# A change to a kernel

A Trainium2 kernel in raw Bass. Each change is traced through the code before it is run; then its result is given, and at the end why.

## The inputs

From the reference program:

~~~python
kernel_name = 'mk_flamingo_gated_d1_seqx_r4_39e51c'
~~~

The reference program's inputs, by name, type and shape:

~~~text
x: float32 [8, 256, 512]
ctx_2048: float32 [8, 256, 512]
g_xattn: float32 [1]
g_ffn: float32 [1]
L0_xattn_ssm_kernel: float32 [32, 512]
L0_xattn_D: float32 [32]
L0_ffn_gate_w: float32 [16, 512]
L0_ffn_w1: float32 [16, 352, 512]
L0_ffn_w2: float32 [16, 512, 352]
L0_ffn_w3: float32 [16, 352, 512]
L0_ffn_sw1: float32 [704, 512]
L0_ffn_sw2: float32 [512, 704]
L0_ffn_sw3: float32 [704, 512]
~~~

## The kernel

This version passes the check below. Parts that the changes do not touch are left out, as marked.

~~~python
# ... lines 1 to 4 stand in the diff
F32R = mybir.dt.float32r
BF16 = mybir.dt.bfloat16
I32 = mybir.dt.int32
U32 = mybir.dt.uint32
ALU = mybir.AluOpType
ACT = mybir.ActivationFunctionType
AX = mybir.AxisListType
P = 128
BATCH, HEADS, HD, L = 8, 32, 8, 512
ROWS = BATCH * HEADS * HD
TILES = ROWS // P
BLOCKS = L // P
# ... lines 17 to 22 left out
EXPERTS, INTER = 16, 352
SHARED = 2
W13 = BLOCKS * 2 * INTER
ICH = (INTER + P - 1) // P
IPAD = ICH * P
# ... lines 28 to 35 stand in the diff
STAGE = SHARED * WROW // TILES
EPS = 1e-5
# ... lines 38 to 43 stand in the diff
    def __add__(self, k):
        return At(self.b + k, self.a, self.i, self.n)
    def __sub__(self, k):
        return self + (-k)
    def __mul__(self, k):
        return At(self.b * k, self.a * k, self.i, self.n)
    def half(self):
        assert self.a % 2 == 0
        return At(self.b // 2, self.a // 2, self.i, self.n)
    @property
    def odd(self):
        assert self.a % 2 == 0
        return self.b % 2
    def within(self, low, high):
        ends = {low <= self.b < high, low <= self.b + self.a * (self.n - 1) < high}
        assert len(ends) == 1
        return ends.pop()
    @property
    def v(self):
        return self.b if self.i is None else self.i * self.a + self.b
def wait(eng, sem, count):
    count = count if isinstance(count, At) else At(count)
    if count.i is None and count.b <= 0:
        return
    assert count.b > 0
    eng.wait_ge(sem, count.v)
def view(ap, offset, dims):
    return bass.AP(ap.tensor, ap.offset + offset, [list(ap.ap[0])] + dims)
def program(nc, x, ctx_ext, conv_rows, conv_d, gates, gate_w, weights, out):
    ctx = ExitStack()
    with ctx:
        def sem(name):
            return ctx.enter_context(nc.semaphore(name))
        def sem2(name):
            return [sem(name + "0"), sem(name + "1")]
        def sb(name, shape, dt=F32, stack=ctx):
            return stack.enter_context(nc.sbuf_tensor(name, shape, dt))
# ... lines 81 to 92 stand in the diff
        bank = [ctx.enter_context(nc.psum_tensor(f"bank{n}", [P, 512], F32)) for n in range(8)]
        ps_conv = [[bank[0], bank[1]], [bank[2], bank[3]]]
        ps_o, ps_q, ps_t, ps_gate = bank[4], bank[5], bank[6], bank[7]
        ps_h, ps_ht, ps_y = [[bank[0], bank[1]], [bank[4], bank[5]]], bank[2], [bank[3], bank[7]]
        ps_rank, ps_total, ps_table = bank[4], bank[5], bank[7]
# ... lines 98 to 112 stand in the diff
        stage = sb2("stage", [P, STAGE], F32, one)
        toep_hi, toep_lo = sb2("toep_hi", [P, 2 * L], F32R, one), sb2("toep_lo", [P, 2 * L], F32R, one)
        tT = sb2("tT", [P, L], F32, one)
        t1 = sb2("t1", [P, L], F32, one)
        x2 = sb2("x2", [P, L], F32, one)
# ... lines 118 to 125 left out
        xn = sb2("xn", [P, L], F32, one)
        q = sb2("q", [P, BLOCKS * GROUPS * EXT], F32, one)
        prod = sb2("prod", [P, PRODROWS * P], F32, one)
        krow = sb("krow", [HEADS, 640], F32, one)
# ... lines 130 to 136 stand in the diff
        hT_hi = sb2("hT_hi", [P, IPAD], F32R)
        hT_lo = sb2("hT_lo", [P, IPAD], F32R)
        ys = sb2("ys", [P, L])
        w_hi = [sb("w_hi0", [P, WROW], F32R)]
        w_lo = [sb("w_lo0", [P, WROW], F32R)]
        route = ExitStack()
        io = sb("io", [P, P], F32, route)
        iob = sb("iob", [P, P], BF16, route)
        upper = sb("upper", [P, P], BF16, route)
        ones = sb("ones", [P, P], BF16, route)
# ... lines 147 to 166 left out
        field = sb("field", [P, 2 * TILES, FIELDS, SLOTS], BF16, route)
# ... lines 168 to 176 left out
        raw = sb("raw", [P, 2 * WROW])
        gates_in = sem("gates_in")
        consts_in, kpad_in, kpad_ok, kpad_out = sem("consts_in"), sem("kpad_in"), sem("kpad_ok"), sem("kpad_out")
        setup_dve, setup_pool, gate_tanh = sem("setup_dve"), sem("setup_pool"), sem("gate_tanh")
# ... lines 181 to 185 left out
        conv_ok, prod_ok, summed = sem("conv_ok"), sem("prod_ok"), sem("summed")
        x2_ok, stat2, std2, rstd2, t_ok = sem("x2_ok"), sem("stat2"), sem("std2"), sem("rstd2"), sem("t_ok")
        t_turned, tT_ok, gate_ok, logits_ok = sem("t_turned"), sem("tT_ok"), sem("gate_ok"), sem("logits_ok")
        shi_ok, slo_ok = sem("shi_ok"), sem("slo_ok")
        x2_out, t_out, tT_out = sem2("x2_out"), sem2("t_out"), sem2("tT_out")
# ... lines 191 to 206 stand in the diff
            for t in range(3):
                turn(At(t))
            n = (TILES - 4) // 2
            with eng.Fori(0, n) as i:
# ... lines 211 to 244 stand in the diff
            wait(eng, kvl2_ok, t)
            wait(eng, ctx_in[p], (t.half() + 1) * 16)
            g, hb = BLOCKS * 2, HD * BATCH
            eng.tensor_tensor(view(kv[:], 0, [[PAIRS * BATCH, g], [hb, 4], [1, hb]]),
# ... lines 249 to 251 left out
            eng.tensor_tensor(view(kv[:], 4 * hb, [[PAIRS * BATCH, g], [1, hb // 2]]),
                              view(cx[p][:], 0, [[EXT * BATCH, g], [1, hb // 2]]),
                              view(cx[p][:], hb // 2, [[EXT * BATCH, g], [1, hb // 2]]),
                              ALU.mult).then_inc(kv_ok, 1)
        def split_toep(eng, t):
# ... lines 257 to 274 stand in the diff
        def field_of(n_):
            return view(field[:], n_ * SLOTS, [[FIELDS * SLOTS, NK], [1, SLOTS]])
        @block.sync
        def _(sp):
# ... lines 279 to 307 left out
            for t in (At(0), At(1)):
                load(t, "xr")
# ... lines 310 to 316 stand in the diff
            def turn(t):
                first, ahead = t.within(0, 1), not t.within(TILES - 2, TILES)
# ... lines 319 to 337 left out
            with sp.Fori(0, n) as i:
                turn(At(1, 2, i, n))
# ... lines 340 to 370 stand in the diff
                for n_ in pieces:
# ... lines 372 to 408 stand in the diff
                act.activation(sd1[t.odd][:, 0:1], mv1[t.odd][:, 1:2], ACT.Sqrt, bias=small[:, 0:1]).then_inc(std1, 1)
            def std_x2(t):
                wait(act, stat2, (t + 1) * 2)
                act.activation(sd2[t.odd][:, 0:1], mv2[t.odd][:, 1:2], ACT.Sqrt, bias=small[:, 0:1]).then_inc(std2, 1)
            def norm_x(t):
# ... lines 414 to 416 left out
                act.activation(xn[p][:], xt[p][:], ACT.Identity, bias=mv1[p][:, 2:3],
                               scale=sd1[p][:, 1:2]).then_inc(xn_ok, 1)
# ... lines 419 to 457 left out
            def turn(t):
# ... lines 459 to 466 left out
                if not t.within(TILES - 1, TILES):
                    std_x(t + 1)
                    norm_x(t + 1)
                    q_copy(t + 1)
# ... lines 471 to 544 stand in the diff
            def stats(src, st, mv, ok, t):
                p = t.odd
                dve.bn_stats(st[p][:], src[p][:]).then_inc(ok, 1)
# ... lines 548 to 611 left out
            dve.memset(prod[0][:], 0.0).then_inc(setup_dve, 1)
            scale_x(At(0))
            dve.memset(prod[1][:], 0.0).then_inc(setup_dve, 1)
# ... lines 615 to 621 stand in the diff
                if not first:
                    residual(t - 1)
                if not first and not t.within(1, 2):
# ... lines 625 to 631 left out
                if not last:
                    scale_x(t + 1)
# ... lines 634 to 645 stand in the diff
            dve.wait_ge(slo_ok, TILES)
            dve.wait_ge(conv_ok, 8 * TILES)
# ... lines 648 to 690 stand in the diff
                ins.then_inc(rt, 1)
# ... lines 692 to 842 left out
            def tables():
# ... lines 844 to 854 left out
                did(dve.tensor_tensor(tab[:, 2, :], tab[:, 2, :], tab[:, 0, :], ALU.add))
                did(dve.tensor_tensor(sf[:, :, 2], tab[:, 3, :], tab[:, 4, :], ALU.add))
                chain()
# ... lines 858 to 864 stand in the diff
                    dve.wait_ge(r_const, 1)
                    dve.memset(texp[:, 0:1], -1.0).then_inc(rt, 1)
                    count[0] += 1
                    did(dve.tensor_scalar(tcmp[:, 0, 0:T_], io[:, 0:T_], float(P), None, ALU.mult))
                    pick_experts(range(T_))
                if u == 2:
                    masks()
                if u == 4:
                    rows_of_experts()
                if u == 5:
                    tiles_of_experts()
                if u == 6:
                    slots()
                if u == 7:
                    softmax_weights()
                if u == 8:
                    tiles_of_choices()
                    places(0)
                if u == 9:
                    places(1)
                    places(2)
                if u == 10:
                    places(3)
                if u == 11:
                    expert_of_tiles()
                if u == 12:
                    halves_of_tiles()
                if u == 13:
                    experts_behind()
                if u == 14:
# ... lines 895 to 901 stand in the diff
            def turn_rows(src, dst, ok):
                for c in range(BLOCKS):
                    last = pe.transpose(dst[:, c * P:(c + 1) * P], src[:, c * P:(c + 1) * P], ident[:])
                last.then_inc(ok, 1)
# ... lines 906 to 949 left out
            def turn(t):
# ... lines 951 to 963 left out
                if not last:
                    turn_q(t + 1)
                sum_rows(t, 2)
# ... lines 967 to 1046 stand in the diff
                        mm = pe.matmul(ps_table[:, 0:FIELDS * SLOTS], place[:, k, :],
# ... lines 1048 to 1054 stand in the diff
                      allow_small_or_imprecise_dtypes=True).then_inc(setup_pool, 1)
            pool.wait_ge(setup_pool, 1)
            pool.tensor_scalar(ident[:], slot_info[:, 0:P].bitcast(F32), 0.0, None, ALU.is_equal).then_inc(setup_pool, 1)
# ... lines 1058 to 1084 left out
            pool.iota(io[:], [[1, P]], base=0, channel_multiplier=0,
                      allow_small_or_imprecise_dtypes=True).then_inc(setup_pool, 1)
            pool.iota(place[:, 0, :], [[1, P]], base=0, channel_multiplier=-1,
                      allow_small_or_imprecise_dtypes=True).then_inc(setup_pool, 1)
            pool.iota(trow[:], [[0, 2], [1, TILES]], base=0, channel_multiplier=0,
                      allow_small_or_imprecise_dtypes=True).then_inc(setup_pool, 1)
# ... lines 1091 to 1157 stand in the diff
    from concourse.bass_utils import run_bass_kernel_spmd as run
    def a(name):
# ... lines 1160 to 1164 left out
    def up(w1, w3):
        w = np.stack([w1, w3], 1).reshape(-1, 2, INTER, BLOCKS, P)
        return w.transpose(0, 4, 3, 1, 2).reshape(-1, P, W13)
    def down(w2):
        w = np.zeros((w2.shape[0], IPAD, L), w2.dtype)
        w[:, :INTER] = w2.transpose(0, 2, 1)
        return w.reshape(-1, ICH, P, L).transpose(0, 2, 1, 3).reshape(-1, P, W2)
    sw1, sw3 = (a("L0_ffn_" + n).reshape(SHARED, INTER, L) for n in ("sw1", "sw3"))
    sw2 = a("L0_ffn_sw2").reshape(L, SHARED, INTER).transpose(1, 0, 2)
    routed = np.concatenate([up(a("L0_ffn_w1"), a("L0_ffn_w3")), down(a("L0_ffn_w2"))], 2)
    shared = np.concatenate([up(sw1, sw3), down(sw2)], 2)
    shared = shared.transpose(1, 0, 2).reshape(P, TILES, STAGE).transpose(1, 0, 2).reshape(SHARED * P, WROW)
# ... lines 1177 to 1188 left out
    aps = [nc.dram_tensor(k, v.shape, mybir.dt.from_np(v.dtype), kind="ExternalInput").ap() for k, v in arrays.items()]
    aps.append(nc.dram_tensor("out_0", (ROWS, L), F32, kind="ExternalOutput").ap())
# ... lines 1191 to 1193 left out
~~~

## The check

Each version is built for the chip and then run in the instruction-level simulator with its race detector on. The run must end, and the outputs must be finite and agree with the reference within bounds. A version can fail by a data race, a semaphore race, a deadlock, NaN or inf, wrong values, a read of memory that it has not written, or a refusal by the build. The simulator fills memory that was never written with NaN and refuses most reads of bytes that still belong to an earlier tile.

## Change 1, to the kernel above

~~~diff
--- before.py
+++ after.py
@@ -1,4 +1,5 @@
 from contextlib import ExitStack
+from dataclasses import dataclass
 import concourse.bass as bass
 from concourse import mybir
 F32 = mybir.dt.float32
@@ -28,8 +29,6 @@
 W2 = ICH * L
 WROW = W13 + W2
 HALF = W13 // 2
-W2_DVE = W13 + (ICH - 1) * L
-UNITS2 = SHARED * TILES
 SLOT_TILES = (2 * ROWS + EXPERTS * (P - 1)) // P
 SLOTS = SLOT_TILES + 1
 KV_DVE = 1280
@@ -38,6 +37,34 @@
 SKIP = 1 << 20
 INFO = 6
 FIELDS = 6
+LEAD = 9
+EVERY = 6
+@dataclass(frozen=True)
+class Unit:
+    n: int
+    routed: bool
+    i: int
+    half: int
+    o: int
+    @property
+    def last(self):
+        return self.routed or self.half == SHARED - 1
+def phase_two():
+    order, rest = [(False, j) for j in range(LEAD)], list(range(LEAD, TILES))
+    for s in range(SLOT_TILES):
+        order.append((True, s))
+        if s % EVERY == EVERY - 1 and rest:
+            order.append((False, rest.pop(0)))
+    assert not rest
+    units = []
+    for o, (routed, i) in enumerate(order):
+        for half in range(1 if routed else SHARED):
+            units.append(Unit(len(units), routed, i, half, o))
+    return order, units
+ORDER, UNITS = phase_two()
+FIRST_R = next(u.n for u in UNITS if u.routed)
+N_UNITS = len(UNITS)
+ROUTED_AT = {u.i: u.n for u in UNITS if u.routed}
 class At:
     def __init__(self, b, a=0, i=None, n=1):
         self.a, self.b, self.i, self.n = (a, b, i, n) if i is not None else (0, b, None, 1)
@@ -81,12 +108,10 @@
         def sb2(name, shape, dt=F32, stack=ctx):
             return [sb(name + "0", shape, dt, stack), sb(name + "1", shape, dt, stack)]
         kpad = nc.dram_tensor("kpad", (HEADS, 640), F32, kind="Internal").ap()
-        x2_rows = nc.dram_tensor("x2_rows", (ROWS, L), F32, kind="Internal").ap()
         t_rows = nc.dram_tensor("t_rows", (ROWS, L), F32, kind="Internal").ap()
         tT_rows = nc.dram_tensor("tT_rows", (ROWS, L), F32, kind="Internal").ap()
         toeplitz = bass.AP(kpad.tensor, 0, [[2 * 640, TILES], [1, P], [640, 2], [1, L]])
         x_t = x.rearrange("(t p) l -> t p l", p=P)
-        x2_t = x2_rows.rearrange("(t p) l -> t p l", p=P)
         t_t = t_rows.rearrange("(t p) l -> t p l", p=P)
         tT_t = tT_rows.rearrange("(t p) l -> t p l", p=P)
         out_t = out.rearrange("(t p) l -> t p l", p=P)
@@ -98,15 +123,14 @@
         ident = sb("ident", [P, P])
         small = sb("small", [P, 8])
         gts = sb("gts", [P, 2])
-        ahop, hop, phop = sb("ahop", [P, 7]), sb("hop", [P, 2]), sb("phop", [P, 5])
+        hop = sb("hop", [P, 2])
         gw = sb("gw", [P, BLOCKS * EXPERTS])
         shared_hi = sb("shared_hi", [P, SHARED * WROW], F32R)
         shared_lo = sb("shared_lo", [P, SHARED * WROW], F32R)
         logits = sb("logits", [P, TILES * EXPERTS])
         slot_info = sb("slot_info", [P, 3 * SLOTS], I32)
         tile_info = sb("tile_info", [P, INFO * SLOTS], I32)
-        gat_i = sb2("gat_i", [P, 3], I32)
-        sca_i = sb2("sca_i", [P, 3], I32)
+        own_row = sb("own_row", [P, TILES], I32)
         one = ExitStack()
         cx = sb2("cx", [P, BLOCKS * GROUPS * EXT], F32, one)
         toep = sb2("toep", [P, 2 * L], F32, one)
@@ -130,7 +154,6 @@
         drow = sb("drow", [HEADS, 1], F32, one)
         one.close()
         tn = sb2("tn", [P, L])
-        x2in = sb2("x2in", [P, L])
         tT_hi = sb2("tT_hi", [P, L], F32R)
         tT_lo = sb2("tT_lo", [P, L], F32R)
         hid = sb2("hid", [P, IPAD])
@@ -191,16 +214,15 @@
         rt, r_const, r_exp, r_count, r_table = sem("rt"), sem("r_const"), sem("r_exp"), sem("r_count"), sem("r_table")
         r_both, r_tiles, r_places, r_weights = sem("r_both"), sem("r_tiles"), sem("r_places"), sem("r_weights")
         r_fields, r_done = sem("r_fields"), sem("r_done")
-        tn_in, x2_in, row_in = sem2("tn_in"), sem2("x2_in"), sem2("row_in")
+        tn_in = sem2("tn_in")
         tile_turned, tTh_ok, tTl_ok = sem("tile_turned"), sem("tTh_ok"), sem("tTl_ok")
         up_ok, silu_ok, hid_ok = sem("up_ok"), sem("silu_ok"), sem("hid_ok")
         hid_turned, hTh_ok, hTl_ok, down_ok = sem("hid_turned"), sem("hTh_ok"), sem("hTl_ok"), sem("down_ok")
-        y_ok, yr_ok, out_ok = sem("y_ok"), sem("yr_ok"), sem2("out_ok")
+        y_ok = sem("y_ok")
         raw_in = [sem2("rawA_in"), sem2("rawB_in"), sem2("rawC_in")]
-        hi2_ok, lo2_ok = sem("hi2_ok"), sem("lo2_ok")
         hi_ok = [sem("hiA_ok"), sem("hiB_ok"), sem("hiC_ok")]
         lo_ok = [sem("loA_ok"), sem("loB_ok"), sem("loC_ok")]
-        gidx_ok, sidx_ok, added, hid_zero = sem("gidx_ok"), sem("sidx_ok"), sem2("added"), sem("hid_zero")
+        added, hid_zero = sem2("added"), sem("hid_zero")
         PIECE = [(0, HALF), (HALF, W13), (W13, WROW)]
         block = ctx.enter_context(nc.Block())
         def pairs(eng, turn):
@@ -211,34 +233,37 @@
                 for o in (3, 4):
                     turn(At(o, 2, i, n))
             turn(At(TILES - 1))
-        LOOP2 = (16, 3)
-        LOOP3 = (6, 19)
-        LAST = SLOT_TILES + 3
         FREE_H = 8
-        def steps(eng, step, after=lambda u: None):
-            for u in range(-1, LOOP2[0]):
-                step(At(u))
-                after(u)
-            with eng.Fori(0, LOOP2[1]) as i:
-                for o in range(4):
-                    step(At(LOOP2[0] + o, 4, i, LOOP2[1]))
-            for u in range(LOOP2[0] + 4 * LOOP2[1], UNITS2 + LOOP3[0]):
-                step(At(u))
-            with eng.Fori(0, LOOP3[1]) as i:
-                for o in range(2):
-                    step(At(UNITS2 + LOOP3[0] + o, 2, i, LOOP3[1]))
-            for u in range(UNITS2 + LOOP3[0] + 2 * LOOP3[1], UNITS2 + LAST):
-                step(At(u))
-        def shared(u):
-            return u.within(0, UNITS2)
-        def routed(u):
-            return u.within(UNITS2, UNITS2 + SLOT_TILES)
-        def tile_of(u):
-            return u.half() if shared(u) else u - TILES
+        def unit(n):
+            return UNITS[n] if 0 <= n < N_UNITS else None
+        def fills_at(n):
+            u, out = unit(n), []
+            if n == 0:
+                out.append(2)
+            if u and u.last:
+                out.append(u.o + 3)
+            return [o for o in out if o < len(ORDER)]
+        def prepares_at(n):
+            u = unit(n)
+            out = [1] if n == 0 else [u.o + 2] if u and u.last else []
+            return [o for o in out if o < len(ORDER)]
+        def split_up_at(n):
+            u = unit(n)
+            if n == FIRST_R - 1:
+                return 0
+            return u.i + 1 if u and u.routed and u.i + 1 < SLOT_TILES else None
+        def split_down_at(n):
+            u = unit(n - 1)
+            return u.i if u and u.routed else None
+        def done_at(n):
+            u = unit(n - 3)
+            return u.o if u and u.last else None
+        def last_unit(o):
+            return max((u.n for u in UNITS if u.o == o), default=-1)
         def half_of(eng, s):
-            return eng.value_load(tile_info[0:1, bass.ds(s.v * INFO + 2, 1)], min_val=0, max_val=WROW)
+            return eng.value_load(tile_info[0:1, s * INFO + 2:s * INFO + 3], min_val=0, max_val=WROW)
         def wait_raw(eng, n, s):
-            wait(eng, raw_in[n][(s - 1).odd], ((s + 1).half()) * 16 if not (s - 1).odd else (s.half() + 1) * 16)
+            eng.wait_ge(raw_in[n][(s - 1) % 2], 16 * ((s + 1) // 2 if s % 2 else s // 2 + 1))
         def form(eng, t):
             p = t.odd
             wait(eng, kvl_ok, t)
@@ -257,18 +282,10 @@
             p = t.odd
             wait(eng, toeph_ok, t + 1)
             eng.tensor_tensor(toep_lo[p][:], toep[p][:], toep_hi[p][:].bitcast(F32), ALU.subtract).then_inc(toepl_ok, 1)
-        def h_bank(u):
-            return ps_h[1 if u.within(FREE_H, UNITS2 + LAST) and u.odd else 0]
-        def y_bank(u):
-            return ps_y[0 if shared(u) else u.odd]
-        def turned_at(u):
-            if shared(u) and not u.odd:
-                return [u.half() + 1]
-            if u.within(UNITS2 - 1, UNITS2):
-                return [At(TILES + 1)]
-            if routed(u) and routed(u + 2):
-                return [tile_of(u + 2)]
-            return []
+        def h_bank(n):
+            return ps_h[1 if n >= FREE_H and n % 2 else 0]
+        def y_bank(o):
+            return ps_y[0 if o < LEAD else o % 2]
         R_PICK = 2 + 2 * TILES
         R_EXP = R_PICK + 7
         NK = 2 * TILES
@@ -310,7 +327,7 @@
                 load(t, "stage")
             def store(t, which):
                 p = t.odd
-                to, src, ready, done = {"x2": (x2_t, x2, x2_ok, x2_out), "t": (t_t, t1, t_ok, t_out),
+                to, src, ready, done = {"x2": (out_t, x2, x2_ok, x2_out), "t": (t_t, t1, t_ok, t_out),
                                         "tT": (tT_t, tT, tT_ok, tT_out)}[which]
                 wait(sp, ready, t + 1)
                 sp.dma_start(to[bass.ds(t.v, 1)].rearrange("x p c -> (x p) c"), src[p][:]).then_inc(done[p], 16)
@@ -340,31 +357,25 @@
                 turn(At(2, 2, i, n))
             for t in range(TILES - 3, TILES - 1):
                 turn(At(t))
-            def load_rows(j):
-                p = j.odd
-                wait(sp, tTl_ok, j - 1)
-                sp.dma_start(tn[p][:], tT_t[bass.ds(j.v, 1)].rearrange("x p c -> (x p) c")).then_inc(tn_in[p], 16)
-                wait(sp, y_ok, j - 1)
-                sp.dma_start(x2in[p][:], x2_t[bass.ds(j.v, 1)].rearrange("x p c -> (x p) c")).then_inc(x2_in[p], 16)
+            def load_rows(o):
+                routed, j = ORDER[o]
+                if not routed:
+                    wait(sp, tTl_ok, o - 1)
+                    sp.dma_start(tn[o % 2][:], tT_t[j]).then_inc(tn_in[o % 2], 16)
             sp.wait_ge(kv_ok, 2 * TILES)
             sp.wait_ge(toepl_ok, TILES)
             for p in (0, 1):
                 sp.wait_ge(tT_out[p], 16)
-                sp.wait_ge(x2_out[p], 16)
-            load_rows(At(0))
-            load_rows(At(1))
+            load_rows(0)
+            load_rows(1)
             turn(At(TILES - 1))
             for which in ("x2", "t", "tT"):
                 store(At(TILES - 1), which)
             for p in (0, 1):
                 for stored in (x2_out, t_out, tT_out):
                     sp.wait_ge(stored[p], 16 * TILES // 2)
-            def store_rows(j):
-                p = j.odd
-                wait(sp, y_ok, j + 1)
-                sp.dma_start(out_t[bass.ds(j.v, 1)].rearrange("x p c -> (x p) c"), ys[p][:]).then_inc(out_ok[p], 16)
             def info(s, field, most):
-                return sp.value_load(tile_info[0:1, bass.ds(s.v * INFO + field, 1)], min_val=0, max_val=most)
+                return sp.value_load(tile_info[0:1, s * INFO + field:s * INFO + field + 1], min_val=0, max_val=most)
             LAST_ROW = (EXPERTS - 1) * P
             def load_next(s, pieces):
                 row, new, half = info(s, 3, LAST_ROW), info(s, 4, 1), info(s, 5, WROW)
@@ -372,37 +383,31 @@
                     a, b = PIECE[n_]
                     wait_raw(sp, n_, s)
                     wait(sp, lo_ok[n_], s)
-                    if n_ == 2:
-                        wait(sp, lo2_ok, s)
                     sp.dma_start(raw[:, bass.ds(half + a, b - a)], weights[bass.ds(row, P), a:b],
-                                 cond=(new > 0)).then_inc(raw_in[n_][s.odd], 16)
-            def step(u):
-                if u.within(0, UNITS2 - 2 * 2) and u.odd:
-                    load_rows((u - 1).half() + 2)
-                if shared(u) and u.odd and shared(u - 3) and u.within(3, UNITS2):
-                    store_rows((u - 3).half())
-                if u.within(UNITS2 - 3, UNITS2 - 2):
+                                 cond=(new > 0)).then_inc(raw_in[n_][s % 2], 16)
+            for n in range(N_UNITS + 3):
+                u = unit(n)
+                for o in fills_at(n):
+                    load_rows(o)
+                if n == FIRST_R - 3:
                     sp.wait_ge(r_done, 1)
-                    row = info(At(0), 0, LAST_ROW)
+                    row = info(0, 0, LAST_ROW)
                     for n_ in range(3):
                         a, b = PIECE[n_]
                         sp.dma_start(raw[:, a:b], weights[bass.ds(row, P), a:b]).then_inc(raw_in[n_][1], 16)
-                    load_next(At(0), (0, 1, 2))
-                if routed(u) and routed(u + 2):
-                    load_next(u + 1 - UNITS2, (0, 1))
-                if routed(u) and routed(u - 2):
-                    load_next(u - 1 - UNITS2, (2,))
-                if u.within(UNITS2 + 2, UNITS2 + 3):
-                    store_rows(At(TILES - 1))
-            steps(sp, step)
+                    load_next(0, (0, 1, 2))
+                if u and u.routed and u.i + 1 < SLOT_TILES - 1:
+                    load_next(u.i + 1, (0, 1))
+                if u and u.routed and 2 <= u.i:
+                    load_next(u.i - 1, (2,))
             for p in (0, 1):
-                sp.wait_ge(added[p], 16 * ((SLOT_TILES + 1 - p) // 2))
-                sp.wait_ge(out_ok[p], 16 * TILES // 2)
+                sp.wait_ge(added[p], 16 * ((len(ORDER) + 1 - p) // 2))
+                sp.wait_ge(x2_out[p], 16 * TILES // 2)
         @block.scalar
         def _(act):
             act.wait_ge(gates_in, 16)
             act.activation(small[:, 1:3], gts[:], ACT.Tanh).then_inc(gate_tanh, 1)
-            act.wait_ge(setup_dve, 3)
+            act.wait_ge(setup_dve, 2)
             act.activation(small[:, 3:4], small[:, 0:1], ACT.Sqrt)
             def std_x(t):
                 wait(act, stat1, (t + 1) * 2)
@@ -471,74 +476,67 @@
                 if not t.within(0, 1):
                     tT_copy(t - 1)
             pairs(act, turn)
-            def tile_hi(j):
-                if j.within(0, TILES):
-                    wait(act, tn_in[j.odd], (j.half() + 1) * 16)
-                    wait(act, up_ok, (j - 1) * 2)
-                    act.activation(tT_hi[j.odd][:], tn[j.odd][:], ACT.Copy).then_inc(tTh_ok, 1)
+            def tile_hi(o):
+                routed, i = ORDER[o]
+                if routed:
+                    act.wait_ge(tile_turned, i + 1)
+                    src = ps_t
                 else:
-                    wait(act, tile_turned, j - TILES + 1)
-                    act.activation(tT_hi[j.odd][:], ps_t[:], ACT.Copy).then_inc(tTh_ok, 1)
-            def step(u):
-                s = u - UNITS2
-                if routed(u - 3):
-                    v = u - 3
-                    wait(act, down_ok, v + 1)
-                    wait(act, added[v.odd], (v - UNITS2).half() * 16)
-                    wait(act, sidx_ok, v - UNITS2 + 1)
-                    if v.within(UNITS2, UNITS2 + 2):
-                        wait(act, out_ok[v.odd], 16 * TILES // 2)
-                    act.activation(ys[v.odd][:], y_bank(v)[:], ACT.Copy,
-                                   scale=sca_i[v.odd][:, 2:3].bitcast(F32)).then_inc(yr_ok, 1)
-                if routed(u + 1):
-                    v = u + 1
-                    half = half_of(act, v - UNITS2)
-                    for n_ in (0, 1):
-                        a, b = PIECE[n_]
-                        wait_raw(act, n_, v - UNITS2)
-                        wait(act, up_ok, v - 1)
-                        c = 1 + n_ + 2 * v.odd
-                        act.activation(ahop[:, c:c + 1], ahop[:, 0:1], ACT.Copy)
-                        act.activation(w_hi[v.odd][:, a:b], raw[:, bass.ds(half + a, b - a)],
-                                       ACT.Copy).then_inc(hi_ok[n_], 1)
-                if routed(u - 1):
-                    v = u - 1
-                    half = half_of(act, v - UNITS2)
-                    wait_raw(act, 2, v - UNITS2)
-                    wait(act, down_ok, v - 1)
-                    c = 5 + v.odd
-                    act.activation(ahop[:, c:c + 1], ahop[:, 0:1], ACT.Copy)
-                    act.activation(w_hi[v.odd][:, W13:W2_DVE], raw[:, bass.ds(half + W13, W2_DVE - W13)],
-                                   ACT.Copy).then_inc(hi_ok[2], 1)
-                if shared(u) or routed(u):
-                    wait(act, hid_turned, u - 1)
-                    if shared(u) and u.within(0, 2):
-                        wait(act, hid_zero, 2)
-                    wait(act, up_ok, u + 1)
-                    act.activation(hid[u.odd][:, 0:INTER], h_bank(u)[0][:, 0:INTER], ACT.Silu).then_inc(silu_ok, 1)
-                v = u - 1
-                if shared(v) or routed(v):
-                    wait(act, down_ok, v - 1)
-                    wait(act, hid_turned, v + 1)
-                    act.activation(hT_hi[v.odd][:], ps_ht[:, 0:IPAD], ACT.Copy).then_inc(hTh_ok, 1)
-                for j in turned_at(u):
-                    tile_hi(j)
-            tile_hi(At(0))
+                    act.wait_ge(tn_in[o % 2], (o // 2 + 1) * 16)
+                    wait(act, up_ok, last_unit(o - 2) + 1)
+                    src = tn[o % 2]
+                act.activation(tT_hi[o % 2][:], src[:], ACT.Copy).then_inc(tTh_ok, 1)
+            tile_hi(0)
             std_x2(At(TILES - 1))
             act.activation(small[:, 4:5], small[:, 0:1], ACT.Silu)
             norm_x2(At(TILES - 1))
-            def after(u):
-                if u == 0:
+            def weigh_out(o):
+                routed, i = ORDER[o]
+                act.wait_ge(down_ok, last_unit(o) + 1)
+                wait(act, added[o % 2], o // 2 * 16)
+                by = slot_info[:, 3 * i + 2:3 * i + 3].bitcast(F32) if routed else small[:, 2:3]
+                act.activation(ys[o % 2][:], y_bank(o)[:], ACT.Copy, scale=by).then_inc(y_ok, 1)
+            for n in range(N_UNITS + 3):
+                if (o := done_at(n)) is not None:
+                    weigh_out(o)
+                if (s := split_up_at(n)) is not None:
+                    half = half_of(act, s)
+                    for n_ in (0, 1):
+                        a, b = PIECE[n_]
+                        wait_raw(act, n_, s)
+                        if s >= 2:
+                            act.wait_ge(up_ok, ROUTED_AT[s - 2] + 1)
+                        act.activation(w_hi[s % 2][:, a:b], raw[:, bass.ds(half + a, b - a)],
+                                       ACT.Copy).then_inc(hi_ok[n_], 1)
+                if (s := split_down_at(n)) is not None:
+                    half = half_of(act, s)
+                    wait_raw(act, 2, s)
+                    if s >= 2:
+                        act.wait_ge(down_ok, ROUTED_AT[s - 2] + 1)
+                    act.activation(w_hi[s % 2][:, W13:WROW], raw[:, bass.ds(half + W13, W2)],
+                                   ACT.Copy).then_inc(hi_ok[2], 1)
+                if unit(n):
+                    wait(act, hid_turned, n - 1)
+                    if n < 2:
+                        act.wait_ge(hid_zero, 2)
+                    act.wait_ge(up_ok, n + 1)
+                    act.activation(hid[n % 2][:, 0:INTER], h_bank(n)[0][:, 0:INTER], ACT.Silu).then_inc(silu_ok, 1)
+                if unit(n - 1):
+                    m = n - 1
+                    wait(act, down_ok, m - 1)
+                    act.wait_ge(hid_turned, m + 1)
+                    act.activation(hT_hi[m % 2][:], ps_ht[:, 0:IPAD], ACT.Copy).then_inc(hTh_ok, 1)
+                for o in prepares_at(n):
+                    tile_hi(o)
+                if n == 0:
                     tT_copy(At(TILES - 1))
-                if u == 4:
+                if n == 4:
                     act.wait_ge(rt, R_EXP)
                     act.activation(lex[:], lex[:], ACT.Exp).then_inc(r_exp, 1)
-            steps(act, step, after)
         @block.vector
         def _(dve):
             dve.memset(krow[:], 0.0).then_inc(setup_dve, 1)
             dve.memset(small[:, 0:1], EPS).then_inc(setup_dve, 1)
-            dve.memset(ahop[:], 0.0).then_inc(setup_dve, 1)
             dve.memset(hop[:], 0.0).then_inc(setup_dve, 1)
             dve.wait_ge(kpad_in, 32)
             dve.tensor_tensor(krow[:, P - 1:P], krow[:, P - 1:P], drow[:], ALU.add).then_inc(kpad_ok, 1)
@@ -615,7 +613,7 @@
             split_kv(At(0))
             split_toep(dve, At(0))
             dve.wait_ge(gate_tanh, 1)
-            dve.wait_ge(setup_dve, 6)
+            dve.wait_ge(setup_dve, 5)
             def turn(t):
                 first, last = t.within(0, 1), t.within(TILES - 1, TILES)
                 products(t, 0)
@@ -634,12 +632,12 @@
                     split_kv(t + 1)
                 products(t, 3)
             pairs(dve, turn)
-            def tile_lo(j):
-                wait(dve, tTh_ok, j + 1)
-                src = tn[j.odd] if j.within(0, TILES) else ps_t
-                dve.tensor_tensor(tT_lo[j.odd][:], src[:], tT_hi[j.odd][:].bitcast(F32),
+            def tile_lo(o):
+                dve.wait_ge(tTh_ok, o + 1)
+                src = ps_t if ORDER[o][0] else tn[o % 2]
+                dve.tensor_tensor(tT_lo[o % 2][:], src[:], tT_hi[o % 2][:].bitcast(F32),
                                   ALU.subtract).then_inc(tTl_ok, 1)
-            tile_lo(At(0))
+            tile_lo(0)
             logits_copy(At(TILES - 2))
             residual(At(TILES - 1))
             scale_x2(At(TILES - 1))
@@ -648,43 +646,6 @@
             dve.memset(hid[0][:, INTER:IPAD], 0.0).then_inc(hid_zero, 1)
             dve.memset(hid[1][:, INTER:IPAD], 0.0).then_inc(hid_zero, 1)
             dve.wait_ge(hid_zero, 2)
-            def step(u):
-                if routed(u + 1):
-                    v = u + 1
-                    half = half_of(dve, v - UNITS2)
-                    for n_ in (0, 1):
-                        a, b = PIECE[n_]
-                        wait(dve, hi_ok[n_], v - UNITS2 + 1)
-                        dve.tensor_tensor(w_lo[v.odd][:, a:b], raw[:, bass.ds(half + a, b - a)],
-                                          w_hi[v.odd][:, a:b].bitcast(F32), ALU.subtract).then_inc(lo_ok[n_], 1)
-                if routed(u - 1):
-                    v = u - 1
-                    half = half_of(dve, v - UNITS2)
-                    wait_raw(dve, 2, v - UNITS2)
-                    wait(dve, down_ok, v - 1)
-                    dve.tensor_scalar(w_hi[v.odd][:, W2_DVE:WROW], raw[:, bass.ds(half + W2_DVE, WROW - W2_DVE)], 1.0,
-                                      None, ALU.mult).then_inc(hi2_ok, 1)
-                    wait(dve, hi2_ok, v - UNITS2 + 1)
-                    dve.tensor_tensor(w_lo[v.odd][:, W2_DVE:WROW], raw[:, bass.ds(half + W2_DVE, WROW - W2_DVE)],
-                                      w_hi[v.odd][:, W2_DVE:WROW].bitcast(F32), ALU.subtract).then_inc(lo2_ok, 1)
-                if shared(u) or routed(u):
-                    wait(dve, silu_ok, u + 1)
-                    dve.tensor_tensor(hid[u.odd][:, 0:INTER], hid[u.odd][:, 0:INTER], h_bank(u)[1][:, 0:INTER],
-                                      ALU.mult).then_inc(hid_ok, 1)
-                v = u - 1
-                if shared(v) or routed(v):
-                    wait(dve, hTh_ok, v + 1)
-                    dve.tensor_tensor(hT_lo[v.odd][:], ps_ht[:, 0:IPAD], hT_hi[v.odd][:].bitcast(F32),
-                                      ALU.subtract).then_inc(hTl_ok, 1)
-                for j in turned_at(u):
-                    tile_lo(j)
-                if u.within(3, UNITS2 + 2) and u.odd:
-                    j = (u - 3).half()
-                    wait(dve, x2_in[j.odd], (j.half() + 1) * 16)
-                    wait(dve, out_ok[j.odd], j.half() * 16)
-                    wait(dve, down_ok, (j + 1) * 2)
-                    dve.scalar_tensor_tensor(ys[j.odd][:], y_bank(j * 2)[:], small[:, 2:3], x2in[j.odd][:],
-                                             ALU.mult, ALU.add).then_inc(y_ok, 1)
             count = [0]
             def did(ins):
                 count[0] += 1
@@ -858,7 +819,7 @@
                 did(dve.tensor_copy(si[:, :, 1], tab[:, 2, :]))
                 chain()
                 dve.tensor_copy(hop[:, 1:2], hop[:, 0:1]).then_inc(r_done, 1)
-            def after(u):
+            def route(u):
                 if u == 1:
                     logits_copy(At(TILES - 1))
                     dve.wait_ge(logits_ok, TILES)
@@ -895,7 +856,31 @@
                     next_experts()
                 if u == 15:
                     tables()
-            steps(dve, step, after)
+            for n in range(N_UNITS + 3):
+                if (s := split_up_at(n)) is not None:
+                    half = half_of(dve, s)
+                    for n_ in (0, 1):
+                        a, b = PIECE[n_]
+                        dve.wait_ge(hi_ok[n_], s + 1)
+                        dve.tensor_tensor(w_lo[s % 2][:, a:b], raw[:, bass.ds(half + a, b - a)],
+                                          w_hi[s % 2][:, a:b].bitcast(F32), ALU.subtract).then_inc(lo_ok[n_], 1)
+                if (s := split_down_at(n)) is not None:
+                    half = half_of(dve, s)
+                    dve.wait_ge(hi_ok[2], s + 1)
+                    dve.tensor_tensor(w_lo[s % 2][:, W13:WROW], raw[:, bass.ds(half + W13, W2)],
+                                      w_hi[s % 2][:, W13:WROW].bitcast(F32), ALU.subtract).then_inc(lo_ok[2], 1)
+                if unit(n):
+                    dve.wait_ge(silu_ok, n + 1)
+                    dve.tensor_tensor(hid[n % 2][:, 0:INTER], hid[n % 2][:, 0:INTER], h_bank(n)[1][:, 0:INTER],
+                                      ALU.mult).then_inc(hid_ok, 1)
+                if unit(n - 1):
+                    m = n - 1
+                    dve.wait_ge(hTh_ok, m + 1)
+                    dve.tensor_tensor(hT_lo[m % 2][:], ps_ht[:, 0:IPAD], hT_hi[m % 2][:].bitcast(F32),
+                                      ALU.subtract).then_inc(hTl_ok, 1)
+                for o in prepares_at(n):
+                    tile_lo(o)
+                route(n)
         @block.tensor
         def _(pe):
             pe.wait_ge(setup_pool, 2)
@@ -967,80 +952,74 @@
             pairs(pe, turn)
             gate(At(TILES - 2))
             sum_rows(At(TILES - 1), 3)
-            def turn_tile(j):
-                wait(pe, row_in[j.odd], ((j - TILES).half() + 1) * 16)
-                wait(pe, tTl_ok, j)
-                turn_rows(tn[j.odd], ps_t, tile_turned)
+            def turn_tile(o):
+                wait(pe, tn_in[o % 2], (o // 2 + 1) * 16)
+                wait(pe, tTl_ok, o)
+                turn_rows(tn[o % 2], ps_t, tile_turned)
             def parts(hi, lo, whi, wlo):
                 return (hi, whi), (hi, wlo), (lo, whi)
             def up(u):
-                j = tile_of(u)
-                wait(pe, hid_ok, u if u.within(0, FREE_H + 1) else u - 1)
-                if shared(u):
-                    whi, wlo, o = shared_hi, shared_lo, u.odd * WROW
-                    wait(pe, slo_ok, TILES)
+                n = u.n
+                wait(pe, hid_ok, n if n <= FREE_H else n - 1)
+                if u.routed:
+                    whi, wlo, f0 = w_hi[u.i % 2], w_lo[u.i % 2], 0
+                    pe.wait_ge(lo_ok[0], u.i + 1)
+                    pe.wait_ge(lo_ok[1], u.i + 1)
                 else:
-                    whi, wlo, o = w_hi[u.odd], w_lo[u.odd], 0
-                    wait(pe, lo_ok[0], u - UNITS2 + 1)
-                    wait(pe, lo_ok[1], u - UNITS2 + 1)
-                wait(pe, tTl_ok, j + 1)
+                    whi, wlo, f0 = shared_hi, shared_lo, u.half * WROW
+                    pe.wait_ge(slo_ok, TILES)
+                pe.wait_ge(tTl_ok, u.o + 1)
                 for c in range(BLOCKS):
-                    for k, (a, w) in enumerate(parts(tT_hi[j.odd], tT_lo[j.odd], whi, wlo)):
-                        for n_, dst in enumerate(h_bank(u)):
-                            f = o + (c * 2 + n_) * INTER
+                    for k, (a, w) in enumerate(parts(tT_hi[u.o % 2], tT_lo[u.o % 2], whi, wlo)):
+                        for n_, dst in enumerate(h_bank(n)):
+                            f = f0 + (c * 2 + n_) * INTER
                             mm = pe.matmul(dst[:, 0:INTER], a[:, c * P:(c + 1) * P], w[:, f:f + INTER],
                                            start=(c == 0 and k == 0), stop=(c == BLOCKS - 1 and k == 2))
                 mm.then_inc(up_ok, 1)
-            def turn_hidden(u):
-                wait(pe, hTl_ok, u)
-                wait(pe, hid_ok, u + 1)
+            def turn_hidden(n):
+                wait(pe, hTl_ok, n)
+                pe.wait_ge(hid_ok, n + 1)
                 for c in range(ICH):
-                    last = pe.transpose(ps_ht[:, c * P:(c + 1) * P], hid[u.odd][:, c * P:(c + 1) * P], ident[:])
+                    last = pe.transpose(ps_ht[:, c * P:(c + 1) * P], hid[n % 2][:, c * P:(c + 1) * P], ident[:])
                 last.then_inc(hid_turned, 1)
             def down(u):
-                if shared(u):
-                    whi, wlo, o = shared_hi, shared_lo, u.odd * WROW + W13
-                    if not u.odd:
-                        wait(pe, y_ok, u.half())
-                    first, last = not u.odd, bool(u.odd)
+                n = u.n
+                if u.routed:
+                    whi, wlo, f0 = w_hi[u.i % 2], w_lo[u.i % 2], W13
+                    pe.wait_ge(lo_ok[2], u.i + 1)
                 else:
-                    whi, wlo, o = w_hi[u.odd], w_lo[u.odd], W13
-                    if u.within(UNITS2, UNITS2 + 2):
-                        wait(pe, y_ok, TILES)
-                    wait(pe, yr_ok, u - UNITS2 - 1)
-                    wait(pe, lo_ok[2], u - UNITS2 + 1)
-                    wait(pe, lo2_ok, u - UNITS2 + 1)
-                    first = last = True
-                wait(pe, hTl_ok, u + 1)
+                    whi, wlo, f0 = shared_hi, shared_lo, u.half * WROW + W13
+                if u.routed or u.half == 0:
+                    wait(pe, y_ok, u.o if u.o <= LEAD else u.o - 1)
+                first, last = u.routed or u.half == 0, u.last
+                pe.wait_ge(hTl_ok, n + 1)
                 for c in range(ICH):
-                    for k, (a, w) in enumerate(parts(hT_hi[u.odd], hT_lo[u.odd], whi, wlo)):
-                        mm = pe.matmul(y_bank(u)[:], a[:, c * P:(c + 1) * P], w[:, o + c * L:o + (c + 1) * L],
+                    for k, (a, w) in enumerate(parts(hT_hi[n % 2], hT_lo[n % 2], whi, wlo)):
+                        mm = pe.matmul(y_bank(u.o)[:], a[:, c * P:(c + 1) * P], w[:, f0 + c * L:f0 + (c + 1) * L],
                                        start=(first and c == 0 and k == 0), stop=(last and c == ICH - 1 and k == 2))
                 mm.then_inc(down_ok, 1)
-            def step(u):
-                if shared(u) or routed(u):
-                    up(u)
-                if shared(u - 1) or routed(u - 1):
-                    turn_hidden(u - 1)
-                for j in turned_at(u):
-                    if not j.within(0, TILES):
-                        turn_tile(j)
-                if shared(u - 2) or routed(u - 2):
-                    down(u - 2)
-            def after(u):
-                if u == 0:
+            for n in range(N_UNITS + 3):
+                if unit(n):
+                    up(unit(n))
+                if unit(n - 1):
+                    turn_hidden(n - 1)
+                for o in prepares_at(n):
+                    if ORDER[o][0]:
+                        turn_tile(o)
+                if unit(n - 2):
+                    down(unit(n - 2))
+                if n == 0:
                     turn_t(At(TILES - 1))
-                if u == 1:
+                if n == 1:
                     gate(At(TILES - 1))
-                if u == 3:
+                if n == 3:
                     pe.wait_ge(r_both, 1)
                     pe.wait_ge(x2_ok, TILES)
                     pe.wait_ge(q_ok, 2 * TILES)
-                    n = TILES * EXPERTS
                     flat = both[:].rearrange("p t e -> p (t e)")
-                    pe.matmul(ps_rank[:, 0:n], upper[:], flat, start=True, stop=True)
-                    pe.matmul(ps_total[:, 0:n], ones[:], flat, start=True, stop=True).then_inc(r_count, 1)
-                if u == 14:
+                    pe.matmul(ps_rank[:, 0:TILES * EXPERTS], upper[:], flat, start=True, stop=True)
+                    pe.matmul(ps_total[:, 0:TILES * EXPERTS], ones[:], flat, start=True, stop=True).then_inc(r_count, 1)
+                if n == 14:
                     pe.wait_ge(r_fields, FIELDS - 1)
                     pe.wait_ge(r_places, 4)
                     for k in range(2 * TILES):
@@ -1048,7 +1027,6 @@
                                        field[:, k, :, :].rearrange("p f s -> p (f s)"),
                                        start=(k == 0), stop=(k == 2 * TILES - 1))
                     mm.then_inc(r_table, 1)
-            steps(pe, step, after)
         @block.gpsimd
         def _(pool):
             pool.iota(slot_info[:, 0:P].bitcast(F32), [[1, P]], base=0, channel_multiplier=-1,
@@ -1091,67 +1069,42 @@
             pool.iota(prow[:], [[0, 2 * TILES]], base=0, channel_multiplier=1,
                       allow_small_or_imprecise_dtypes=True).then_inc(setup_pool, 1)
             pool.memset(ones[:], 1.0).then_inc(setup_pool, 1)
-            pool.memset(phop[:], 0.0).then_inc(setup_pool, 1)
-            pool.wait_ge(setup_pool, 8)
+            pool.wait_ge(setup_pool, 7)
             pool.tensor_copy(iob[:], io[:]).then_inc(setup_pool, 1)
             pool.tensor_scalar(upper[:], place[:, 0, :], 0.0, None, ALU.is_gt).then_inc(setup_pool, 1)
-            pool.wait_ge(setup_pool, 10)
-            pool.memset(phop[:, 1:2], 0.0).then_inc(r_const, 1)
-            def hold(n):
-                pool.tensor_tensor(phop[:, n:n + 1], phop[:, 0:1], phop[:, 0:1], ALU.add)
-            def gather(s):
-                p = s.odd
-                if s.within(0, 2):
-                    wait(pool, tTl_ok, s + TILES - 1)
-                wait(pool, tile_turned, s - 1)
-                wait(pool, row_in[p], s.half() * 16)
-                pool.tensor_copy(gat_i[p][:], slot_info[:, bass.ds(s.v * 3, 3)]).then_inc(gidx_ok, 1)
-                wait(pool, gidx_ok, s + 1)
-                hold(1 + p)
-                pool.indirect_dma_start(out=tn[p][:], out_offset=None, in_=t_rows,
-                                        in_offset=bass.IndirectOffsetOnAxis(ap=gat_i[p][:, 0:1], axis=0),
-                                        bounds_check=ROWS - 1, oob_is_err=False).then_inc(row_in[p], 16)
-            def scatter(s):
-                p = s.odd
-                if s.within(0, 1):
-                    for k in (0, 1):
-                        pool.wait_ge(out_ok[k], 16 * TILES // 2)
-                wait(pool, yr_ok, s + 1)
-                prev = s - 1
-                if not s.within(0, 1):
-                    wait(pool, added[prev.odd], (prev.half() + 1) * 16)
-                hold(3 + p)
-                pool.indirect_dma_start(out=out, out_offset=bass.IndirectOffsetOnAxis(ap=sca_i[p][:, 1:2], axis=0),
-                                        in_=ys[p][:], in_offset=None, bounds_check=ROWS - 1, oob_is_err=False,
-                                        compute_op=ALU.add).then_inc(added[p], 16)
-            def scatter_index(s):
-                p = s.odd
-                wait(pool, added[p], s.half() * 16)
-                pool.tensor_copy(sca_i[p][:], slot_info[:, bass.ds(s.v * 3, 3)]).then_inc(sidx_ok, 1)
-            def step(u):
-                s = u - UNITS2
-                if routed(u + 3):
-                    if s.within(-3, -2):
-                        pool.wait_ge(r_done, 1)
-                    gather(s + 3)
-                if routed(u - 3):
-                    scatter(s - 3)
-                if routed(u - 2):
-                    scatter_index(s - 2)
-                if routed(u - 1):
-                    v = u - 1
-                    half = half_of(pool, v - UNITS2)
-                    wait(pool, hi_ok[2], v - UNITS2 + 1)
-                    pool.tensor_tensor(w_lo[v.odd][:, W13:W2_DVE], raw[:, bass.ds(half + W13, W2_DVE - W13)],
-                                       w_hi[v.odd][:, W13:W2_DVE].bitcast(F32), ALU.subtract).then_inc(lo_ok[2], 1)
-            def after(u):
-                if u == 0:
+            pool.wait_ge(setup_pool, 9)
+            pool.iota(own_row[:], [[P, TILES]], base=0, channel_multiplier=1).then_inc(r_const, 1)
+            pool.wait_ge(r_const, 1)
+            def gather(o):
+                routed, i = ORDER[o]
+                if not routed:
+                    return
+                if i == 0:
+                    pool.wait_ge(r_done, 1)
+                wait(pool, tTl_ok, o - 1)
+                pool.indirect_dma_start(out=tn[o % 2][:], out_offset=None, in_=t_rows,
+                                        in_offset=bass.IndirectOffsetOnAxis(ap=slot_info[:, 3 * i:3 * i + 1], axis=0),
+                                        bounds_check=ROWS - 1, oob_is_err=False).then_inc(tn_in[o % 2], 16)
+            def add_out(o):
+                routed, i = ORDER[o]
+                rows = slot_info[:, 3 * i + 1:3 * i + 2] if routed else own_row[:, i:i + 1]
+                pool.wait_ge(y_ok, o + 1)
+                if o > 0:
+                    pool.wait_ge(added[(o - 1) % 2], ((o - 1) // 2 + 1) * 16)
+                pool.indirect_dma_start(out=out, out_offset=bass.IndirectOffsetOnAxis(ap=rows, axis=0),
+                                        in_=ys[o % 2][:], in_offset=None, bounds_check=ROWS - 1, oob_is_err=False,
+                                        compute_op=ALU.add).then_inc(added[o % 2], 16)
+            for n in range(N_UNITS + 3):
+                for o in fills_at(n):
+                    gather(o)
+                if (o := done_at(n)) is not None:
+                    add_out(o)
+                if n == 8:
                     pool.wait_ge(r_tiles, 1)
                     pool.wait_ge(r_weights, 1)
                     for n_, what in enumerate((trow[:], prow[:], wpart[:, 0, :], wpart[:, 1, :], wpart[:, 2, :])):
                         pool.tensor_tensor(field_of(n_ if n_ < 2 else n_ + 1), field_of(2),
                                            view(what, 0, [[1, NK], [0, SLOTS]]), ALU.mult).then_inc(r_fields, 1)
-            steps(pool, step, after)
 def kernel(**inputs):
     import numpy as np
     import concourse.bacc as bacc
~~~

### Trace

1. Hunks in order.
- Constants: `LEAD`, `EVERY`, `phase_two`, `ORDER`, `UNITS`, `FIRST_R`, `ROUTED_AT` replace the unit arithmetic.
- `x2_rows`, `x2in`, `ahop`, `phop`, `gat_i`, `sca_i` go; `own_row` comes.
- Semaphores `x2_in`, `row_in`, `yr_ok`, `out_ok`, `hi2_ok`, `lo2_ok`, `gidx_ok`, `sidx_ok` go; `tn_in`, `y_ok`, `added` serve all work.
- `steps` loops become unrolled `for n in range(N_UNITS + 3)` with `fills_at`, `prepares_at`, `split_*_at`, `done_at`.
- Bank choice: `h_bank(n)`, `y_bank(o)`.
- SP: x2 is stored into `out_t`; `load_rows(o)` loads own tiles only; the `x2_out` wait of 16 is removed.
- ACT: `tile_hi(o)`, `weigh_out(o)`, whole W2 split. DVE: `tile_lo(o)`, `route(n)` at the end of each trip. PE: `turn_tile(o)`, `up`, `down`.
- Pool: gathers and accumulating scatters straight from `slot_info` and `own_row`.
- Setup counts move by one (DVE 3 to 2 and 6 to 5; Pool 8 to 7 and 10 to 9).

2. Numbers. ROWS is 2048 and TILES is 16. SLOT_TILES is (4096 + 16*127)//128 = 6128//128 = 47. `ORDER` has own tiles 0..8 at o = 0..8, then routed slot 0 at o = 9. Own tiles follow slots 5, 11, 17, 23, 29, 35 and 41: seven, exactly tiles 9..15, so `assert not rest` holds. There are 63 entries and 32 + 47 = 79 units. Own entry o < 9 has units 2o and 2o+1, so FIRST_R is 18.

3. Setup counts. DVE increments for krow, small, hop, prod0 and prod1 make 5, as waited. ACT's wait of 2 covers `small[:, 0:1]`. Pool loses one memset, so 7 and 9 agree. The listed buffers removed include two of 2 KiB per partition; `own_row` costs 64 bytes, so space shrinks.

4. Can an add into `out` meet an x2 store in flight, now that an early wait is gone? The first add is `add_out(0)` at n = 4, after `y_ok` 1 from `weigh_out(0)`. On ACT, `tile_hi(2)` stands at n = 1, before it, and waits `tn_in[0]` at 32. That comes from `load_rows(2)`, which SP issues after `sp.wait_ge(stored[p], 16 * TILES // 2)` for every store. The wait on full DMA completion orders all x2 stores before the first add. Closed by that line.

5. Do successive accumulating DMAs overlap? The Trainium skill warns that another write landing between an accumulate's read and write is lost. `pool.wait_ge(added[(o - 1) % 2], ((o - 1) // 2 + 1) * 16)` lets only one run: o = 1 waits `added[0]` at 16, o = 2 waits `added[1]` at 16. `ys[o % 2]` is rewritten only after `added[o % 2]` at o//2*16. Closed.

6. Can two increments meet a `tn_in` wait? Loads on one parity are o and o+2. Load o+2 waits `tTl_ok` at o+1, which means tile o has been consumed after its 16 arrived. The producers, SP and Pool, are therefore ordered. Closed for the values.

7. First trips. At n = 0, `prepares_at` gives 1 and `fills_at` gives 2. `load_rows(2)` waits `tTl_ok` 1, from `tile_lo(0)` before the loop. At n = 4, PE's `down` of unit 2 waits `y_ok` 1; ACT's `weigh_out(0)` at the top of its n = 4 needs `down_ok` 2, issued by PE at n = 3. No cycle here.

8. The first routed tile, o = 9. Fill: `u.o + 3` = 9 at o = 6, whose last unit is 13, so Pool calls `gather(9)` at n = 13. Since i = 0, it executes `pool.wait_ge(r_done, 1)`. Preparation: `u.o + 2` = 9 at o = 7, whose last unit is 15, so PE, ACT and DVE prepare tile 9 at n = 15. The routing result is also made at 15: `if u == 15: tables()`, whose printed end is `dve.tensor_copy(hop[:, 1:2], hop[:, 0:1]).then_inc(r_done, 1)`. Which comes first on DVE?

9. DVE's trip ends with `for o in prepares_at(n): tile_lo(o)` and only then `route(n)`. At n = 15, `tile_lo(9)` precedes `route(15)`. Following the waits:
- `tile_lo(9)`: `dve.wait_ge(tTh_ok, 10)`. The tenth increment is ACT's `tile_hi(9)`.
- `tile_hi(9)`: `act.wait_ge(tile_turned, 1)`, which is raised by `turn_rows(tn[o % 2], ps_t, tile_turned)` in `turn_tile(9)`.
- `turn_tile(9)`: waits `tn_in[1]` at (9//2 + 1)*16 = 80. Own loads 1, 3, 5 and 7 give 64; `load_rows(9)` does nothing because `routed` is true. The missing 16 come from `gather(9)`.
- `gather(9)`: waits `r_done` 1, from `route(15)`, behind `tile_lo(9)` on DVE.

The circle is DVE to ACT to PE to Pool to DVE.

10. Could anything break it? Lines 692 to 842 are left out, but `tables` fills the slot columns through `si` just before raising `r_done`, and `route` calls it only at 15. PE's table matmul at n = 14 is issued before `turn_tile(9)`, so `r_table` does arrive; the matmul is not what is missing. The old order prepared the first routed tile at unit 31, long after 15, so the hazard is new with LEAD = 9.

11. Is another stop met sooner? Pool's n = 8 block waits `r_tiles` and `r_weights`, produced by routing trips whose printed calls lie at 8 and 7, and `add_out(2)` before it needs `y_ok` 3 from ACT's n = 8. `h_bank(9)` uses banks 4 and 5 with FREE_H unchanged. `ps_table` in bank 7 is first overwritten by entry 9's `down` at n = 20. No earlier fault appears.

12. Weighing. The riskiest data accesses, the adds into `out`, are ordered. The cycle at n = 15 depends on no data and no timing; every schedule reaches it, with SP also held at n = FIRST_R - 3 = 15 on `r_done`. The forecast is a deadlock among DVE, ACT, PE and Pool.

Verdict before the run: it deadlocks (chance of passing: 3 in 100).

### Result

The version deadlocked.

~~~text
DeadlockException: Deadlock detected!
simulate(): machine quiescent with 7 timeline(s) still parked — deadlock:
  Core 0: DVE waits for ACT, ACT waits for PE, PE waits for PL, PL waits for DVE.
  The program has branches, so an instruction said to be still to come may never run.
  Core 0: DVE is stuck at I-9381 (TensorTensor, kernel.py:638): tTh_ok (Sem164) is 9 and must be >= 10. ACT I-5885 (Activation, kernel.py:488) would add 1, but ACT is stuck at it; 53 more instructions would add to it.
  Core 0: ACT is stuck at I-5885 (Activation, kernel.py:488): tile_turned (Sem163) is 0 and must be >= 1. PE I-13075 (Matmult, kernel.py:889) would add 1, but comes 4 instructions after I-13071, where PE is stuck; 46 more instructions would add to it.
  Core 0: PE is stuck at I-13071 (EventSemaphore, just before kernel.py:889): tn_in1 (Sem162) is 64 and must be >= 80. PL I-16337 (DMACopy, kernel.py:1085) would add 16, but comes 2 instructions after I-16334, where PL is stuck; 26 more instructions would add to it.
  Core 0: PL is stuck at I-16334 (EventSemaphore, just before kernel.py:1085): r_done (Sem160) is 0 and must be >= 1. DVE I-9396 (TensorCopy, kernel.py:821) would add 1, but comes 10 instructions after I-9381, where DVE is stuck.
  Core 0: SP is stuck at I-241 (TensorLoad, kernel.py:378): r_done (Sem160) is 0 and must be >= 1. DVE I-9396 (TensorCopy, kernel.py:821) would add 1, but comes 10 instructions after I-9381, where DVE is stuck.
~~~

## Trying a fix

Step 9 found this circle. DVE stands in `tile_lo(9)` with `tTh_ok` at 9, ACT has `tile_turned` 0, PE has `tn_in1` 64 of 80, Pool and SP have `r_done` 0. Calling `route(n)` before the `prepares_at(n)` loop supplies `r_done` and keeps LEAD at 9.

~~~diff
--- before.py
+++ after.py
@@ -879,7 +879,7 @@
                     dve.tensor_tensor(hT_lo[m % 2][:], ps_ht[:, 0:IPAD], hT_hi[m % 2][:].bitcast(F32),
                                       ALU.subtract).then_inc(hTl_ok, 1)
+                route(n)
                 for o in prepares_at(n):
                     tile_lo(o)
-                route(n)
         @block.tensor
         def _(pe):
~~~

At n = 15 DVE now needs only `r_table`, which PE raises at n = 14, so `r_done` releases `gather(9)`, then PE, ACT and `tile_lo(9)`. Earlier routing calls wait on work that PE and ACT do without the same trip's `tile_lo`. Counts and space stay. The main risk is a fault in the routed units, which have never run: the raw-weight loads, or the offsets read straight from `slot_info`. Their printed waits match, so a pass is likelier than not. Chance of passing: 74 in 100.

The patched version stopped with an error in the simulator.

~~~text
RuntimeError: Attempt to update semaphore #162 tn_in1 in software dma but it must start at 0 and instead its value is 64
~~~

### A second try, on top of the first

The first try's cause stands and its circle is gone: `gather(9)` now passes `r_done` and its DMA runs. It meets a fault that the circle hid. The message says a software DMA may only update a semaphore that starts at 0, and `tn_in1` holds 64. That is four increments of 16 by SP's `load_rows` for entries 1, 3, 5 and 7. The change merged `row_in` into `tn_in`, so `.then_inc(tn_in[o % 2], 16)` in `gather` adds to SP's semaphore. The even parity would fail likewise: `load_rows` for 0, 2, 4, 6 and 8 gives `tn_in[0]` 80. A repair must give the gathers their own pair and count each kind separately, since own tiles 9 to 15 still come through SP between routed ones. `added` is raised by Pool alone and needs nothing.

~~~diff
--- before.py
+++ after.py
@@ -215,5 +215,5 @@
         r_both, r_tiles, r_places, r_weights = sem("r_both"), sem("r_tiles"), sem("r_places"), sem("r_weights")
         r_fields, r_done = sem("r_fields"), sem("r_done")
-        tn_in = sem2("tn_in")
+        tn_in, row_in = sem2("tn_in"), sem2("row_in")
         tile_turned, tTh_ok, tTl_ok = sem("tile_turned"), sem("tTh_ok"), sem("tTl_ok")
         up_ok, silu_ok, hid_ok = sem("up_ok"), sem("silu_ok"), sem("hid_ok")
@@ -259,4 +259,8 @@
             u = unit(n - 3)
             return u.o if u and u.last else None
+        def wait_rows(eng, o):
+            routed = ORDER[o][0]
+            count = sum(1 for k in range(o % 2, o + 1, 2) if ORDER[k][0] == routed)
+            eng.wait_ge((row_in if routed else tn_in)[o % 2], 16 * count)
         def last_unit(o):
             return max((u.n for u in UNITS if u.o == o), default=-1)
@@ -483,5 +487,5 @@
                     src = ps_t
                 else:
-                    act.wait_ge(tn_in[o % 2], (o // 2 + 1) * 16)
+                    wait_rows(act, o)
                     wait(act, up_ok, last_unit(o - 2) + 1)
                     src = tn[o % 2]
@@ -954,5 +958,5 @@
             sum_rows(At(TILES - 1), 3)
             def turn_tile(o):
-                wait(pe, tn_in[o % 2], (o // 2 + 1) * 16)
+                wait_rows(pe, o)
                 wait(pe, tTl_ok, o)
                 turn_rows(tn[o % 2], ps_t, tile_turned)
@@ -1085,5 +1089,5 @@
                 pool.indirect_dma_start(out=tn[o % 2][:], out_offset=None, in_=t_rows,
                                         in_offset=bass.IndirectOffsetOnAxis(ap=slot_info[:, 3 * i:3 * i + 1], axis=0),
-                                        bounds_check=ROWS - 1, oob_is_err=False).then_inc(tn_in[o % 2], 16)
+                                        bounds_check=ROWS - 1, oob_is_err=False).then_inc(row_in[o % 2], 16)
             def add_out(o):
                 routed, i = ORDER[o]
~~~

`row_in` starts at 0 and only Pool raises it. `gather(9)` brings `row_in[1]` to 16, which `turn_tile(9)` awaits; the first own tile after it, entry 15, awaits `tn_in[1]` at 80, its fifth load there. Buffer reuse still hangs on `tTl_ok`, so no ordering is lost. Two semaphores return where the change dropped more. The risk left is a later fault in the routed units, such as the weight loads, none of which has run yet. Chance of passing: 75 in 100.

The patched version passed the check.

The pass bears out both rules, on the simulator and not on a chip. The patch cures both faults. At every trip with both, `tile_lo` now queues behind `route(n)`, though n = 15 alone needed it. "DVE now needs only `r_table`" is false: `dve.wait_ge(silu_ok, n + 1)` and the `hTh_ok` wait come first. The first try's word on earlier routing calls, and on where DVE waits for `r_table`, rested on left-out lines. No other place needs mending.

## Why change 1 failed

Two rules decide it. The first comes from the code and the message: a wait cannot be met by an increment queued behind it on a chain of in-order engines. The old kernel kept clear of this: slot 0 was gathered at u = 29 and prepared at u = 30, long after `tables` at 15. A chip would be harmed too: the Trainium skill's page on hangs lists unsatisfiable semaphore waits as a cause.

The second is that a semaphore raised by a DMA issued from Pool must be 0 at its first such use. The Trainium skill's page on DMA asks for a dedicated semaphore that is 0 at first DMA use. The old kernel kept to it with `row_in`, raised by Pool's gathers alone, beside `tn_in`, raised by SP's loads. The change dropped `row_in` and kept every count right, but a right count does not meet a rule on the starting value.

The trace in hindsight. Steps 8 and 9 decided the deadlock.

Step 10 is false in one number: "prepared the first routed tile at unit 31". In the old `turned_at`, u = 30 gives `u.half() + 1` = 16, which is slot 0; 31 gives `TILES + 1`, the second. The argument stands.

Step 6 asked whether two increments can meet one `tn_in` wait and closed it "for the values". The counts and the order do hold, but the sharing itself was the second fault, and the step never asked what value a Pool DMA's semaphore starts from.

Step 11's word on where `r_tiles` and `r_weights` are raised rests on left-out lines; Pool got past its n = 8 block, so both came in time. Steps 4 and 5 were exercised in the first run only for adds before the stop; the patched version ran all 63 and passed.

To carry over. When unrolled work is reordered so that a consumer moves earlier, compare its trip number with that of the producer on every engine in the chain, and within one trip check which is issued first. When semaphores are merged, check who raises them and from what value, besides the counts.
